# Vision transformer tower with gated retention and soft mixture of experts

A Trainium2 kernel in raw Bass, and a series of changes to it. Each change is traced through the code, then its result is given.

The kernel processes 64 images as 32 pairs in a software pipeline: step `i` embeds and mixes pair `i`, normalises pair `i - 1`, and builds the routing of pair `i - 2`. The sync engine loads `x_sb` and stores `h2` and the combine weights to DRAM, while the tensor, vector and scalar engines hand PSUM banks to each other, and SBUF buffers also to and from GpSimd, through counting semaphores. A second phase runs 32 expert units through a ring of six weight slots, and the last phase combines the expert outputs with the stored `h2`. The weight slots, the early staging buffers and the late buffers share one SBUF region, so semaphore waits must separate their uses in time.

## The inputs

The reference program's inputs, by name, type and shape:

~~~text
x: float32 [64, 3, 224, 224]
L0_tok_W: float32 [192, 768]
L0_attn_log_slope: float32 [12]
L0_attn_Wq: float32 [192, 192]
L0_attn_Wk: float32 [192, 192]
L0_attn_Wv: float32 [192, 192]
L0_attn_Wo: float32 [192, 192]
L0_attn_Wg1: float32 [192, 16]
L0_attn_Wg2: float32 [16, 192]
L0_attn_ln_w: float32 [192]
L0_attn_ln_b: float32 [192]
L0_ffn_slots: float32 [64, 192]
L0_ffn_scale: float32 [64]
L0_ffn_fc1_weight: float32 [64, 192, 768]
L0_ffn_fc1_bias: float32 [64, 768]
L0_ffn_fc2_weight: float32 [64, 768, 192]
L0_ffn_fc2_bias: float32 [64, 192]
L0_ffn_norm_weight: float32 [192]
~~~

## The kernel

This version passes the check below. Parts that the changes do not touch are left out, as marked.

~~~python
from contextlib import ExitStack
import concourse.bass as bass
from concourse import mybir
F32 = mybir.dt.float32
F32R = mybir.dt.float32r
ALU = mybir.AluOpType
ACT = mybir.ActivationFunctionType
AX = mybir.AxisListType.X
NB, C_IN, IMG, PATCH = 64, 3, 224, 16
GRID = IMG // PATCH
TOK = GRID * GRID
T = TOK // 2
PT = 2 * TOK
NP = NB // 2
D = 192
KP = PATCH * PATCH * C_IN // 128
G = D // 2
H = 12
HD = D // H
HG = H // 2
RANK = 16
ZL, ZT = 32, 64
ZK = ZT + RANK
S = 64
F = 768
FH = F // 2
FJ = F // 128
NU = S // 2
RING = 6
TURNS, REST = NU // RING, NU % RING
assert RING % 2 == 0 and REST % 2 == 0
DEEP = 4
REGION = 34704
EARLY = 4
STAGE_AT = 4 * 24832
SLOT = 3 * F + 2 * FJ * D
READY = (NU - RING, NU - REST, NU)
Y2 = 3
assert RING % Y2 == 0
BANK = 512
EPS = 1e-5
ORDER = [(0, 0), (0, 1), (1, 0), (1, 1)]
PAIRS = HG // 2
SC_AT = 2
V_AT = (4, 2)
LT_AT = 256
def vit_tower(nc, xT, W, Wq, Wk, Wv, Wo, Wg1, Wg2, log_slope, row_slope, ln_w, ln_b, slots, scale, fc1, fc1b, fc2, fc2b,
              norm_w, out):
    h2_dram = nc.dram_tensor("h2_dram", [NP, T, 4, D], F32, kind="Internal").ap()
    comb_dram = nc.dram_tensor("comb_dram", [NP, 128, TOK], F32, kind="Internal").ap()
    y2_dram = nc.dram_tensor("y2_dram", [S, 2, NP, D], F32, kind="Internal").ap()
    y2_rows = y2_dram.rearrange("(u s) a p d -> u (s a p) d", s=2)
    out_v = out.rearrange("b t d -> (b t) d").rearrange("(p x m) d -> p m x d", x=4, m=T)
    with ExitStack() as ctx:
        def sb(name, shape):
            return ctx.enter_context(nc.sbuf_tensor(name, shape, F32))
        def sb_r(name, shape):
            return ctx.enter_context(nc.sbuf_tensor(name, shape, F32R))
        def sem(name):
            return ctx.enter_context(nc.semaphore(name))
        ps = ctx.enter_context(nc.psum_tensor("ps", [128, 8, BANK], F32))
# ... lines 62 to 69 left out
        def placer(at):
            at = [at]
            def place(name, shape, dtype=F32):
                size = 4
                for n in shape[1:]:
                    size *= n
                t = nc.alloc_sbuf_tensor_at(name, shape, dtype, offset=at[0])
                at[0] += -(-size // 32) * 32
                assert at[0] <= region_at + 4 * fence.shape[1], (name, at[0] - region_at)
                return t
            return place
# ... lines 81 to 89 left out
        qm = place("qm", [G, 2, 2, PT])
        zs, gw = place("zs", [ZK, PT], F32R), place("gw", [ZK, D], F32R)
        kts = place("kts", [T, 2, D])
        wvh, wvl = place("wvh", [128, 2, D], F32R), place("wvl", [128, 2, D], F32R)
        qs, qd = place("qs", [G, 2, 2, T]), place("qd", [G, 2, 2, T])
        state = place("state", [G, 4, G])
        vpad = place("vpad", [T, 4, H * 32])
        dec = place("dec", [T, H, T])
        gt = place("gt", [G, 2, PT])
        p_sb = place("p_sb", [T, 2, 2, HG * T])
        place = placer(region_at + STAGE_AT)
        wst = place("wst", [128, KP, D])
        wqst, wkst, gst = place("wqst", [128, 2, D + RANK]), place("wkst", [128, 2, D]), place("gst", [ZK, D])
        sl, slq = place("sl", [S, D]), place("slq", [S, D])
        bst = place("bst", [128, F])
        wvst = place("wvst", [128, 2, D])
        dist, steps = place("dist", [T, T]), place("steps", [G, T])
        place = placer(region_at)
        w1v, w2v = [], []
        hg = place("hg", [128, F])
        hgT = place("hgT", [128, FJ, 128])
        y2st = place("y2st", [128, Y2, D])
        for n in range(RING):
            if n == EARLY:
                place = placer(region_at + STAGE_AT)
            w1v.append(place(f"w1v{n}", [128, 3, F]))
            w2v.append(place(f"w2v{n}", [128, 2, FJ, D]))
        slot_at = [region_at + 4 * (2 * F + Y2 * D + n * SLOT) for n in range(EARLY)]
        place = placer(slot_at[REST])
        y2r = place("y2r", [128, NP, D])
        place = placer(slot_at[EARLY - 1] + 4 * SLOT)
        cbuf, h2r = place("cbuf", [128, DEEP, TOK]), place("h2r", [T, DEEP, 4, D])
        place = placer(region_at + STAGE_AT)
        y2b = place("y2b", [128, DEEP, D])
        res, o_sb = place("res", [T, DEEP, 4, D]), place("o_sb", [T, DEEP, 4, D])
        og = sb("og", [G, 2, PT])
        hb = sb("hb", [T, 4, D])
        t2 = sb("t2", [T, 4, D])
        gn = sb("gn", [T, 4, D])
        sq = sb("sq", [T, 4, D])
        h2 = sb("h2", [T, 4, D])
        xn = sb("xn", [T, 4, D])
        tokT = sb("tokT", [G, 2, PT])
        wo = sb("wo", [G, 2, D])
        slT = sb("slT", [G, 2, S])
        mask, parity = sb("mask", [G, HG]), sb("parity", [G, 2])
        slope, rslope = sb("slope", [T, H]), sb("rslope", [G, 2])
        left = sb("left", [T, 1])
        kdec = sb("kdec", [T, H])
        qdec = sb("qdec", [G, 2, T])
        lnw, lnb, nw = sb("lnw", [T, D]), sb("lnb", [T, D]), sb("nw", [T, D])
        slst = sb("slst", [S, 4])
        st1, mv1 = sb("st1", [T, 4, 6]), sb("mv1", [T, 4, 2])
        st2, mv2 = sb("st2", [T, 4, 6]), sb("mv2", [T, 4, 2])
        rstd1, ve1, ve2, ra = sb("rstd1", [T, 4]), sb("ve1", [T, 4]), sb("ve2", [T, 2, 4]), sb("ra", [T, 2, 4])
        rstd2, amp, mur = ra[:, 0], ra[:, 1], sb("mur", [T, 4])
        ss, nra, nrb, nrm, invn, cosc = (sb(n, [T, 4]) for n in ("ss", "nra", "nrb", "nrm", "invn", "cosc"))
        expo = sb("expo", [128, 4, 4])
        ve = sb("ve", [128, DEEP, 4])
        Es = sb("Es", [128, TOK])
        lneg, lsum, lrec = (sb(n, [128, 1]) for n in ("lneg", "lsum", "lrec"))
        DT = sb("DT", [T, 2, 128])
# ... lines 152 to 170 left out
        kt_mm, kts_rdy, s_mm, s_sb = sem("kt_mm"), sem("kts_rdy"), sem("s_mm"), sem("s_sb")
        w_split, tables = sem("w_split"), sem("tables")
        zh_rdy, zl_rdy = sem("zh_rdy"), sem("zl_rdy")
        g_mm, g_sb = sem("g_mm"), sem("g_sb")
        q_mm, q_sb = sem("q_mm"), sem("q_sb")
        v_mm, v_sb = sem("v_mm"), sem("v_sb")
        ht_mm, hb_sb = sem("ht_mm"), sem("hb_sb")
        sc_mm, p_rdy = sem("sc_mm"), sem("p_rdy")
        val_mm, pv_mm, og_sb = sem("val_mm"), sem("pv_mm"), sem("og_sb")
        wo_mm = sem("wo_mm")
        mv1_rdy, rstd1_rdy = sem("mv1_rdy"), sem("rstd1_rdy")
        t1_rdy, t2_rdy = sem("t1_rdy"), sem("t2_rdy")
        mv2_rdy, ra_rdy = sem("mv2_rdy"), sem("ra_rdy")
        ve1_rdy, ve2_rdy, ve4_rdy, nrb_rdy = sem("ve1_rdy"), sem("ve2_rdy"), sem("ve4_rdy"), sem("nrb_rdy")
        mur_rdy = sem("mur_rdy")
        h2_rdy, gn_rdy, xn_rdy, ss_rdy = sem("h2_rdy"), sem("gn_rdy"), sem("xn_rdy"), sem("ss_rdy")
        nra_rdy, nrm_rdy, invn_rdy, cosc_rdy = (sem(n) for n in ("nra_rdy", "nrm_rdy", "invn_rdy", "cosc_rdy"))
        h2_stored = sem("h2_stored")
        tokT_mm, tokT_sb = sem("tokT_mm"), sem("tokT_sb")
        lg_mm, Lt_rdy, lneg_rdy = sem("lg_mm"), sem("Lt_rdy"), sem("lneg_rdy")
        Es_rdy, lrec_rdy = sem("Es_rdy"), sem("lrec_rdy")
        lt_mm, cmx_rdy, Lc_rdy, Ec_rdy = (sem(n) for n in ("lt_mm", "cmx_rdy", "Lc_rdy", "Ec_rdy"))
        csum_rdy, crec_rdy, Cn_rdy = sem("csum_rdy"), sem("crec_rdy"), sem("Cn_rdy")
        dt_mm, DT_sb = sem("dt_mm"), sem("DT_sb")
        y_mm, y_sb, yT_mm, yT_sb = sem("y_mm"), sem("y_sb"), sem("yT_mm"), sem("yT_sb")
        cb_mm, cb_sb, comb_stored = sem("cb_mm"), sem("cb_sb"), sem("comb_stored")
        w_loaded = [sem(f"w_loaded{n}") for n in range(RING)]
        pick_rdy, fc1_mm, gelu_rdy = sem("pick_rdy"), sem("fc1_mm"), sem("gelu_rdy")
        tr_mm, hgT_rdy, fc2_mm, y2st_rdy = (sem(n) for n in ("tr_mm", "hgT_rdy", "fc2_mm", "y2st_rdy"))
        y2_stored = [sem(f"y2_stored{n}") for n in range(Y2)]
        h2r_loaded = [sem(f"h2r_loaded{n}") for n in range(DEEP)]
        y2r_loaded = sem("y2r_loaded")
        cbuf_loaded = [sem(f"cbuf_loaded{n}") for n in range(DEEP)]
        y2b_rdy, cmb_mm, res_rdy = (sem(n) for n in ("y2b_rdy", "cmb_mm", "res_rdy"))
        mv3_rdy, rstd3_rdy = sem("mv3_rdy"), sem("rstd3_rdy")
        nb3_rdy, o_rdy = sem("nb3_rdy"), sem("o_rdy")
        out_stored = [sem(f"out_stored{n}") for n in range(DEEP)]
        def phase1(eng, step):
            step(0, True, False, False, False, True)
            step(1, True, True, False, False, True)
            step(2, True, True, True, False, True)
# ... lines 212 to 224 left out
        def phase3(eng, step):
            for n in range(DEEP):
                step(n, n, 0)
            with eng.Fori(1, NP // DEEP) as w:
                for n in range(DEEP):
                    step(DEEP * w + n, n, w)
        def at_start(w):
            return isinstance(w, int) and w == 0
        block = ctx.enter_context(nc.Block())
        @block.sync
        def _(sp):
# ... lines 236 to 250 left out
            def load_weights(u, n):
                sp.dma_start(w1v[n][:, :, :], fc1[u]).then_inc(w_loaded[n], 16)
                sp.dma_start(w2v[n][:, :, :, :], fc2[u]).then_inc(w_loaded[n], 16)
            def store_h2(j):
                sp.wait_ge(h2_rdy, 4 * j + 4)
                sp.dma_start(h2_dram[j], h2[:, :, :]).then_inc(h2_stored, 16)
            def store_comb(j):
                sp.wait_ge(cb_sb, j + 1)
                sp.dma_start(comb_dram[j], cst[:, :]).then_inc(comb_stored, 16)
            def load_x(i):
                sp.wait_ge(xl_rdy, KP * i)
                sp.dma_start(x_sb[:, :, :], xT[i]).then_inc(x_loaded, 16)
            load_x(1)
            def step(i, d):
                load_x(i + 2)
                if d:
                    store_h2(i - 2)
                    store_comb(i - 2)
            step(0, False)
            sp.wait_ge(k_mm, 2)
            for n in range(EARLY, RING):
                load_weights(n, n)
            step(1, False)
            with sp.Fori(2, NP - 2) as i:
                step(i, True)
            store_h2(NP - 4)
            store_comb(NP - 4)
            sp.wait_ge(hT_mm, 2 * NP)
# ... lines 279 to 291 left out
            def load_comb(p, n):
                sp.dma_start(cbuf[:, n], comb_dram[p]).then_inc(cbuf_loaded[n], 16)
            def load_h2(p, n):
                sp.dma_start(h2r[:, n], h2_dram[p]).then_inc(h2r_loaded[n], 16)
            def slot_step(u, n):
                sp.wait_ge(fc2_mm, u + 1)
                load_weights(u + RING, n)
            with sp.Fori(0, TURNS - 1) as v:
                for n in range(RING):
                    slot_step(RING * v + n, n)
            for n in range(REST):
                slot_step(RING * (TURNS - 1) + n, n)
            sp.wait_ge(h2_stored, 16 * NP)
            sp.wait_ge(comb_stored, 16 * NP)
            for n in range(DEEP):
                load_comb(n, n)
                load_h2(n, n)
            sp.wait_ge(fc2_mm, RING * TURNS - 2)
            for u0, u1 in zip((0,) + READY[:-1], READY):
                for m in range(Y2):
                    sp.wait_ge(y2_stored[m], 16 * ((u1 - m + Y2 - 1) // Y2))
                for a in range(2):
                    rows = slice(64 * a + 2 * u0, 64 * a + 2 * u1)
                    sp.dma_start(y2r[rows, :, :], y2_dram[2 * u0:2 * u1, a]).then_inc(y2r_loaded, 16)
            with sp.Fori(0, NP // DEEP - 1) as w:
                for n in range(DEEP):
                    p = DEEP * w + n
                    sp.wait_ge(cmb_mm, p + 1)
                    load_comb(p + DEEP, n)
                    sp.wait_ge(res_rdy, p + 1)
                    load_h2(p + DEEP, n)
            for n in range(DEEP):
                sp.wait_ge(out_stored[n], 16 * (NP // DEEP))
        @block.gpsimd
        def _(pool):
# ... lines 327 to 343 left out
            pool.wait_ge(dist_st, 3)
            pool.tensor_scalar(dist[:, :], dist[:, :], 0.0, None, ALU.max).then_inc(dist_st, 1)
            def split_x(i, chunks):
                for k in chunks:
                    pool.wait_ge(xh_rdy, 2 * i + k // (KP // 2) + 1)
                    pool.tensor_tensor(xl[:, k], x_sb[:, k], xh[:, k].bitcast(F32), ALU.subtract)\
                        .then_inc(xl_rdy, 1)
# ... lines 351 to 357 left out
            pool.wait_ge(sl_st, 2)
            pool.tensor_scalar(slst[:, 1:2], slst[:, 1:2], EPS, None, ALU.max).then_inc(sl_st, 1)
            def step(i, a, c, d, d_before, more):
                if d:
                    inverse_norms(i - 2)
                if a:
                    pool.wait_ge(hTh_rdy, 2 * i + 1)
                    pool.tensor_tensor(hTl[:, 0], hT[:, 0], hTh[:, 0].bitcast(F32), ALU.subtract)\
                        .then_inc(hTl_rdy[0], 1)
                if c:
                    first_norm(i - 1, 0)
                if d:
                    scaled_tokens(i - 2)
                if c:
                    first_norm(i - 1, 1)
                if a:
                    for g in range(2):
                        pool.wait_ge(q_sb, 2 * i + g + 1)
                        pool.tensor_tensor(qd[:, g], qs[:, g],
                                           qdec[:, g].unsqueeze(1).to_broadcast([G, 2, T]), ALU.mult)\
                            .then_inc(qd_rdy, 1)
                if more:
                    if c:
                        pool.wait_ge(gn_rdy, 4 * i)
                    split_x(i + 1, range(KP))
                if c:
                    token_scales(i - 1)
                if d:
                    combine_weights(i - 2)
            def inverse_norms(j):
                pool.wait_ge(nrm_rdy, j + 1)
                pool.tensor_tensor(invn[:, :], nrm[:, :], expo[0:T, 0], ALU.pow).then_inc(invn_rdy, 1)
            def first_norm(j, x):
                c = slice(2 * x, 2 * x + 2)
                pool.wait_ge(mv1_rdy, 4 * j + 2 * x + 2)
                pool.tensor_tensor(ve1[:, c], mv1[:, c, 1], expo[0:T, 3, c], ALU.add).then_inc(ve1_rdy, 1)
                pool.wait_ge(ve1_rdy, 2 * j + x + 1)
                pool.tensor_tensor(rstd1[:, c], ve1[:, c], expo[0:T, 0, c], ALU.pow).then_inc(rstd1_rdy, 1)
# ... lines 396 to 403 left out
            def scaled_tokens(j):
                pool.wait_ge(ra_rdy, j + 1)
                if not (isinstance(j, int) and j == 0):
                    pool.wait_ge(y_mm, j)
                for t in range(4):
                    pool.tensor_tensor(xn[0:T, t], gn[0:T, t], amp[:, t:t + 1].to_broadcast([T, D]), ALU.mult)\
                        .then_inc(xn_rdy, 1)
            def combine_weights(j):
                pool.wait_ge(crec_rdy, j + 1)
                pool.tensor_tensor(Cn[:, :, :].rearrange("p (k a) s -> p a k s", a=2),
                                   Ec[:, :, :].rearrange("p (a k) s -> p a k s", a=2),
                                   crec[:, :].rearrange("p (a k) -> p a k", a=2).unsqueeze(3)
                                   .to_broadcast([T, 2, 2, S]), ALU.mult).then_inc(Cn_rdy, 1)
            phase1(pool, step)
            pool.wait_ge(bias1_rdy, 2)
# ... lines 419 to 426 left out
                    .then_inc(pick_rdy, 1)
            phase2(pool, slot_step)
            def out_rstd(p, n):
                pool.wait_ge(mv3_rdy, 4 * p + 4)
                pool.tensor_tensor(ve[0:T, n], mv3[:, n, :, 1], expo[0:T, 3], ALU.add).then_inc(ve4_rdy, 1)
                pool.wait_ge(ve4_rdy, p + 1)
                pool.tensor_tensor(rstd3[:, n], ve[0:T, n], expo[0:T, 0], ALU.pow).then_inc(rstd3_rdy, 1)
            def bias(p, n):
                pool.tensor_tensor(y2b[:, n], y2r[:, p], b2[:, :], ALU.add).then_inc(y2b_rdy, 1)
            pool.wait_ge(y2r_loaded, 32 * len(READY))
            for n in range(DEEP):
                bias(n, n)
            with pool.Fori(0, NP // DEEP - 1) as w:
                for n in range(DEEP):
                    p = DEEP * w + n
                    out_rstd(p, n)
                    pool.wait_ge(cmb_mm, p + 1)
                    bias(p + DEEP, n)
            for n in range(DEEP):
                out_rstd(NP - DEEP + n, n)
        @block.scalar
        def _(act):
# ... lines 449 to 457 left out
            def use_table(func):
                act.activation(warm[:, 1:2], warm[:, 0:1], func)
            def round_x(i, k):
                act.wait_ge(x_loaded, 16 * i + 16)
                c = slice(k * KP // 2, (k + 1) * KP // 2)
                act.activation(xh[:, c], x_sb[:, c], ACT.Copy).then_inc(xh_rdy, 1)
            for k in range(2):
                round_x(0, k)
            def step(i, a, c, d, d_before, more):
                if d:
                    second_norm(i - 2)
                if a:
                    turned_h(i, 0)
                if d:
                    act.wait_ge(tokT_mm, i - 1)
                    act.activation(tokT[:, :, :], ps[0:G, 5:7, 0:PT], ACT.Copy).then_inc(tokT_sb, 1)
                if a:
                    use_table(ACT.Silu)
                    turned_h(i, 1)
                if more:
                    for k in range(2):
                        round_x(i + 1, k)
                if a:
                    for g in range(2):
                        act.wait_ge(q_mm, 2 * i + g + 1)
                        act.activation(qm[:, g, 0], ps[0:G, g, 0:PT], ACT.Silu, scale=parity[:, 0:1])
                        act.activation(qm[:, g, 1], ps[0:G, g, 0:PT], ACT.Silu, scale=parity[:, 1:2])
                        second = ps[0:G, g, 0:PT].rearrange("p (a c m) -> p a c m", a=2, c=2)[:, :, 1]
                        act.activation(qs[:, g], second, ACT.Silu).then_inc(q_sb, 1)
                    for row in (0, ZT):
                        act.activation(zs[row:row + RANK, :], ps[G:G + RANK, 1, 0:PT], ACT.Copy).then_inc(zh_rdy, 1)
                    for g in range(2):
                        act.wait_ge(v_mm, 2 * i + g + 1)
                        dst = vpad[:, 2 * g:2 * g + 2].rearrange("p t (j q d) -> p (t j) q d", q=4, d=HD)
                        src = ps[0:T, V_AT[g], 0:2 * D].rearrange("p (j q d) -> p j q d", q=2, d=HD)
                        act.activation(dst[:, :, 0:4:3, :], src, ACT.Silu).then_inc(v_sb, 1)
                    for g in range(2):
                        act.wait_ge(k_mm, 2 * i + g + 1)
                        act.activation(kT[:, g], ps[0:G, g, 0:PT], ACT.Silu).then_inc(k_sb, 1)
                if c:
                    for t in range(4):
                        act.wait_ge(gn_rdy, 4 * (i - 1) + t + 1)
                        act.activation(sq[:, t], gn[0:T, t], ACT.Square, accum_out=ss[:, t:t + 1]).then_inc(ss_rdy, 1)
                if a:
                    if c:
                        act.wait_ge(og_sb, 2 * i)
                    for g in range(2):
                        act.wait_ge(g_mm, 2 * i + g + 1)
                        act.activation(gt[:, g], ps[0:G, g, 0:PT], ACT.Tanh, scale=0.5).then_inc(g_sb, 1)
                if d:
                    use_table(ACT.Exp)
                    exponentials(i - 2)
                    dispatch(i - 2, d_before)
            def second_norm(j):
                act.wait_ge(mur_rdy, j + 1)
                if not (isinstance(j, int) and j == 0):
                    act.wait_ge(h2_stored, 16 * j)
                for t in range(4):
                    act.activation(h2[0:T, t], t2[0:T, t], ACT.Identity, scale=ra[:, 0, t:t + 1],
                                   bias=mur[:, t:t + 1]).then_inc(h2_rdy, 1)
            def turned_h(i, k):
                act.wait_ge(hT_mm, 2 * i + k + 1)
                act.activation(hT[:, k], ps[:, k, 0:PT], ACT.Copy).then_inc(hT_sb, 1)
                act.wait_ge(hT_sb, 2 * i + k + 1)
                act.activation(hTh[:, k], hT[:, k], ACT.Copy).then_inc(hTh_rdy, 1)
            def exponentials(j):
                act.wait_ge(lneg_rdy, j + 1)
                act.activation(Es[:, :], ps[:, 7, LT_AT:LT_AT + TOK], ACT.Exp, bias=lneg[:, 0:1],
                               accum_out=lsum[:, 0:1]).then_inc(Es_rdy, 1)
                act.wait_ge(Lc_rdy, j + 1)
                act.activation(Ec[:, :, :], Lc[:, :, :], ACT.Exp).then_inc(Ec_rdy, 1)
            def dispatch(j, d_before):
                act.wait_ge(dt_mm, j + 1)
                act.activation(DT[:, :, :], ps[0:T, 1, 0:256].rearrange("p (c s) -> p c s", c=2),
                               ACT.Copy).then_inc(DT_sb, 1)
                act.wait_ge(lrec_rdy, j + 1)
                act.wait_ge(y_mm, j + 1)
# ... lines 535 to 537 left out
                act.wait_ge(cb_mm, j + 1)
                act.activation(cst[:, :], ps[:, 4, 0:TOK], ACT.Copy).then_inc(cb_sb, 1)
                act.wait_ge(yT_mm, j + 1)
                for dst, c in ((yT0, slice(0, 2 * S)), (yT1, slice(2 * S, 3 * S))):
                    act.activation(dst[:, :, :].rearrange("x s (a p) -> x a s p", a=2)[:, :, :, j],
                                   ps[:, 7, c].rearrange("x (a s) -> x a s", a=2), ACT.Copy).then_inc(yT_sb, 1)
            phase1(act, step)
            def slot_step(u, n, v):
                act.wait_ge(fc1_mm, u + 1)
                act.activation(hg[:, :].rearrange("p (x f) -> p x f", x=2), ps[:, 0:2, 0:FH], ACT.Gelu)\
                    .then_inc(gelu_rdy, 1)
                if not (isinstance(u, int) and u == 0):
                    store_y2(u - 1, (n - 1) % Y2)
            def store_y2(u, m):
                act.wait_ge(y2st_rdy, u + 1)
                act.dma_start(y2_rows[u], y2st[:, m, :]).then_inc(y2_stored[m], 16)
            phase2(act, slot_step)
            store_y2(NU - 1, (NU - 1) % Y2)
# ... lines 556 to 567 left out
        def _(dve):
# ... lines 569 to 585 left out
            dve.wait_ge(w_split, 2)
            dve.tensor_tensor(wl[:, :, :], wst[:, :, 0:128], wh[:, :, :].bitcast(F32), ALU.subtract).then_inc(w_split, 1)
            dve.tensor_tensor(whl[:, :, 64:128], wst[:, :, 128:D], whl[:, :, 0:64].bitcast(F32), ALU.subtract)\
                .then_inc(w_split, 1)
            dve.wait_ge(loaded, 16 * N_LOADS)
            dve.tensor_copy(wqh[:, :, :], wqst[:, :, :]).then_inc(w_split, 1)
            dve.tensor_copy(wkh[:, :, :], wkst[:, :, :]).then_inc(w_split, 1)
            dve.tensor_copy(gw[:, :], gst[:, :]).then_inc(w_split, 1)
            dve.tensor_copy(wvh[:, :, :], wvst[:, :, :]).then_inc(w_split, 1)
            dve.wait_ge(w_split, 8)
            dve.tensor_tensor(wvl[:, :, :], wvst[:, :, :], wvh[:, :, :].bitcast(F32), ALU.subtract).then_inc(w_split, 1)
            dve.tensor_tensor(wql[:, :, :], wqst[:, :, :], wqh[:, :, :].bitcast(F32), ALU.subtract).then_inc(w_split, 1)
            dve.tensor_tensor(wkl[:, :, :], wkst[:, :, :], wkh[:, :, :].bitcast(F32), ALU.subtract).then_inc(w_split, 1)
            low = slice(ZT, ZK)
            dve.tensor_tensor(gw[low, :], gst[low, :], gw[low, :].bitcast(F32), ALU.subtract).then_inc(w_split, 1)
            dve.tensor_scalar(wo[0:G], wo[0:G], 0.5, None, ALU.mult).then_inc(wo_halved, 1)
            dve.tensor_tensor_reduce(out=slq[:, :], in0=sl[:, :], in1=sl[:, :], scale=1.0, scalar=0.0,
                                     op0=ALU.mult, op1=ALU.add, accum_out=slst[:, 0:1]).then_inc(sl_st, 1)
            dve.wait_ge(sl_st, 3)
            dve.reciprocal(slst[:, 2:3], slst[:, 1:2]).then_inc(sl_st, 1)
            dve.wait_ge(sl_st, 4)
            dve.tensor_scalar(slq[:, :], sl[:, :], slst[:, 2:3], slst[:, 3:4], ALU.mult, ALU.mult)\
                .then_inc(sl_st, 1)
            dve.tensor_copy(bias1[:, :], bst[:, :]).then_inc(bias1_rdy, 1)
            dve.wait_ge(bias1_rdy, 1)
            dve.tensor_tensor(bias1[S:128, :], bst[S:128, :], bias1[S:128, :].bitcast(F32), ALU.subtract)\
                .then_inc(bias1_rdy, 1)
            dve.wait_ge(slT_mm, 1)
# ... lines 614 to 618 left out
            def statistics(j, x):
                dve.wait_ge(wo_mm, 2 * j + x + 1)
                for t in (2 * x, 2 * x + 1):
                    dve.bn_stats(st1[:, t, :], ps[0:T, 2 + x, (t % 2) * D:(t % 2) * D + D])
            def first_norm(j, x):
                statistics(j, x)
                dve.drain()
                for t in (2 * x, 2 * x + 1):
                    dve.bn_aggr(mv1[:, t, :], st1[:, t, :]).then_inc(mv1_rdy, 1)
                dve.wait_ge(mv1_rdy, 4 * j + 2 * x + 2)
                if x == 0 and not (isinstance(j, int) and j == 0):
                    dve.wait_ge(h2_rdy, 4 * j)
                for t in (2 * x, 2 * x + 1):
                    dve.scalar_tensor_tensor(t2[0:T, t], ps[0:T, 2 + x, (t % 2) * D:(t % 2) * D + D],
                                             mv1[:, t, 0:1], lnw[:, :], ALU.subtract, ALU.mult)\
                        .then_inc(t1_rdy, 1)
            def residual(j, x):
                dve.wait_ge(rstd1_rdy, 2 * j + x + 1)
                for t in (2 * x, 2 * x + 1):
                    dve.wait_ge(t1_rdy, 4 * j + t + 1)
                    dve.scalar_tensor_tensor(t2[0:T, t], t2[0:T, t], rstd1[:, t:t + 1], hb[0:T, t],
                                             ALU.mult, ALU.add).then_inc(t2_rdy, 1)
            def residual_statistics(j, x):
                for t in (2 * x, 2 * x + 1):
                    dve.wait_ge(t2_rdy, 4 * j + t + 1)
                    dve.bn_stats(st2[:, t, :], t2[0:T, t])
                dve.drain()
                for t in (2 * x, 2 * x + 1):
                    dve.bn_aggr(mv2[:, t, :], st2[:, t, :]).then_inc(mv2_rdy, 1)
            def tokens(j):
# ... lines 649 to 652 left out
                for t in range(4):
                    dve.scalar_tensor_tensor(gn[0:T, t], t2[0:T, t], mv2[:, t, 0:1], nw[:, :],
                                             ALU.subtract, ALU.mult).then_inc(gn_rdy, 1)
            def token_norms(j):
                dve.wait_ge(ss_rdy, 4 * j + 4)
                dve.wait_ge(ra_rdy, j + 1)
                dve.tensor_tensor(nra[:, :], ss[:, :], amp, ALU.mult).then_inc(nra_rdy, 1)
                dve.wait_ge(nra_rdy, j + 1)
                dve.tensor_tensor(nrb[:, :], nra[:, :], amp, ALU.mult).then_inc(nrb_rdy, 1)
                dve.wait_ge(nrb_rdy, j + 1)
                dve.tensor_scalar(nrm[:, :], nrb[:, :], EPS * EPS, None, ALU.max).then_inc(nrm_rdy, 1)
                dve.scalar_tensor_tensor(mur[:, :], mv2[:, :, 0], -1.0, rstd2, ALU.mult, ALU.mult).then_inc(mur_rdy, 1)
            def cosine_scales(j):
                dve.wait_ge(invn_rdy, j + 1)
                dve.tensor_tensor(cosc[:, :], amp, invn[:, :], ALU.mult).then_inc(cosc_rdy, 1)
            def decay(i, k):
                g, a = ORDER[k]
# ... lines 670 to 677 left out
            def gated(i, g):
                dve.wait_ge(pv_mm, 4 * i + 2 * g + 2)
                dve.wait_ge(g_sb, 2 * i + g + 1)
                dve.scalar_tensor_tensor(og[:, g], gt[:, g], 1.0, ps[0:G, 5 + g, 0:PT],
                                         ALU.add, ALU.mult).then_inc(og_sb, 1)
            def cosines(j):
                dve.wait_ge(lg_mm, j + 1)
                dve.wait_ge(cosc_rdy, j + 1)
                lg = ps[0:T, 7, 0:4 * S].rearrange("p (x s) -> p x s", s=S)
                dve.tensor_tensor(Lt[:, :, :], lg, cosc[:, :].unsqueeze(2).to_broadcast([T, 4, S]),
                                  ALU.mult).then_inc(Lt_rdy, 1)
                dve.wait_ge(Lt_rdy, j + 1)
                dve.reduce_max(cmx[:, :], Lt[:, :, :], AX).then_inc(cmx_rdy, 1)
                dve.wait_ge(cmx_rdy, j + 1)
                dve.tensor_tensor(Lc[:, :, :], Lt[:, :, :], cmx[:, :].unsqueeze(2).to_broadcast([T, 4, S]),
                                  ALU.subtract).then_inc(Lc_rdy, 1)
            def slot_maxima(j):
                dve.wait_ge(lt_mm, j + 1)
                dve.reduce_max(lneg[:, :], ps[:, 7, LT_AT:LT_AT + TOK], AX, negate=True).then_inc(lneg_rdy, 1)
            def sums(j):
                dve.wait_ge(Es_rdy, j + 1)
                dve.reciprocal(lrec[:, :], lsum[:, :]).then_inc(lrec_rdy, 1)
                dve.wait_ge(Ec_rdy, j + 1)
                dve.reduce_sum(csum[:, :], Ec[:, :, :], AX).then_inc(csum_rdy, 1)
                dve.wait_ge(csum_rdy, j + 1)
                dve.reciprocal(crec[:, :], csum[:, :]).then_inc(crec_rdy, 1)
            def step(i, a, c, d, d_before, more):
                if d:
                    token_norms(i - 2)
                if c:
                    first_norm(i - 1, 0)
                    residual(i - 1, 0)
                    residual_statistics(i - 1, 0)
                if a:
                    dve.wait_ge(hTh_rdy, 2 * i + 2)
                    dve.tensor_tensor(hTl[:, 1], hT[:, 1], hTh[:, 1].bitcast(F32), ALU.subtract)\
                        .then_inc(hTl_rdy[1], 1)
                if c:
                    first_norm(i - 1, 1)
                if d:
                    cosine_scales(i - 2)
                    cosines(i - 2)
                if c:
                    residual(i - 1, 1)
                    residual_statistics(i - 1, 1)
                if a:
                    if c:
                        dve.wait_ge(t2_rdy, 4 * i)
                    dve.wait_ge(ht_mm, i + 1)
                    dve.tensor_tensor(hb[:, :, :].rearrange("p (x t) d -> p x t d", x=2),
                                      ps[0:T, 5:7, 0:2 * D].rearrange("p x (t d) -> p x t d", t=2),
                                      lnb[:, :].unsqueeze(1).unsqueeze(1).to_broadcast([T, 2, 2, D]), ALU.add)\
                        .then_inc(hb_sb, 1)
                    dve.wait_ge(zh_rdy, 2 * i + 2)
                    dve.tensor_tensor(zs[ZL:ZL + RANK, :], ps[G:G + RANK, 1, 0:PT], zs[0:RANK, :].bitcast(F32),
                                      ALU.subtract).then_inc(zl_rdy, 1)
                if c:
                    tokens(i - 1)
                if d and not a:
                    slot_maxima(i - 2)
                if a:
                    decay(i, 0)
                    dve.wait_ge(kt_mm, i + 1)
                    dve.tensor_tensor(kts[:, :, :].rearrange("p a (h d) -> p a h d", h=H),
                                      ps[0:T, 5, 0:2 * D].rearrange("p (a h d) -> p a h d", a=2, h=H),
                                      kdec[:, :].unsqueeze(1).unsqueeze(3).to_broadcast([T, 2, H, HD]),
                                      ALU.mult).then_inc(kts_rdy, 1)
                    if d:
                        slot_maxima(i - 2)
                    decay(i, 1)
                    dve.wait_ge(s_mm, i + 1)
                    dve.tensor_tensor(state[:, :, :].rearrange("p x (h d) -> p x h d", h=HG),
                                      ps[0:G, 6, 0:4 * G].rearrange("p (x h d) -> p x h d", x=4, h=HG),
                                      mask[:, :].unsqueeze(1).unsqueeze(3).to_broadcast([G, 4, HG, HD]),
                                      ALU.mult).then_inc(s_sb, 1)
                if d:
                    sums(i - 2)
                if a:
                    decay(i, 2)
                    gated(i, 0)
                    decay(i, 3)
                    gated(i, 1)
            phase1(dve, step)
            def slot_step(u, n, v):
# ... lines 762 to 765 left out
                if not (isinstance(u, int) and u < Y2):
                    dve.wait_ge(y2_stored[m], 16 * (RING // Y2 * v + n // Y2))
                dve.wait_ge(fc2_mm, u + 1)
                dve.tensor_copy(y2st[:, m], ps[:, 4 + n % 2, 0:D]).then_inc(y2st_rdy, 1)
            phase2(dve, slot_step)
# ... lines 771 to 787 left out
            def shift(p, n):
                dve.wait_ge(rstd3_rdy, p + 1)
                dve.scalar_tensor_tensor(nb3[:, n], mv3[:, n, :, 0], -1.0, rstd3[:, n],
                                         ALU.mult, ALU.mult).then_inc(nb3_rdy, 1)
            phase3(dve, out_step)
            shift(NP - 1, DEEP - 1)
        @block.tensor
        def _(pe):
            pe.wait_ge(w_split, 4)
            pe.wait_ge(pick_sum, 1)
            def product(out, hi, lo, x_hi, x_lo, start, stop):
                pe.matmul(out, hi, x_lo, start=start, stop=False)
                pe.matmul(out, lo, x_hi, start=False, stop=False)
                return pe.matmul(out, hi, x_hi, start=False, stop=stop)
            def project(i, g, hi, lo, done, more=0):
                for k in range(2):
                    pe.wait_ge(hTl_rdy[k], i + 1)
                    c = slice(g * G, (g + 1) * G + more)
                    mm = product(ps[0:G + more, g, 0:PT], hi[:, k, c], lo[:, k, c], hTh[:, k], hTl[:, k],
                                 k == 0, k == 1)
                mm.then_inc(done, 1)
            def gate(i):
                pe.wait_ge(k_sb, 2 * i + 2)
                for g in range(2):
                    pe.matmul(ps[0:G, g, 0:PT], gw[:, g * G:(g + 1) * G], zs[:, :], start=True, stop=True)\
                        .then_inc(g_mm, 1)
            def slots_turned():
                pe.wait_ge(ident_st, 2)
                pe.wait_ge(sl_st, 5)
                for k in range(2):
                    mm = pe.transpose(ps[0:G, 7, k * S:(k + 1) * S], slq[:, k * G:(k + 1) * G], ident[0:S, 0:S])
                mm.then_inc(slT_mm, 1)
            def project_out(j, x):
                pe.wait_ge(og_sb, 2 * j + 2)
                for t in (2 * x, 2 * x + 1):
                    for k in range(2):
                        mm = pe.matmul(ps[0:T, 2 + x, (t % 2) * D:(t % 2) * D + D],
                                       og[0:G, k, t * T:(t + 1) * T], wo[0:G, k], start=(k == 0), stop=(k == 1))
                mm.then_inc(wo_mm, 1)
            def embed(i, g, c):
                if c:
                    pe.wait_ge(g_sb, 2 * i - 1 + g)
                for k in range(KP):
                    if g == 0:
                        pe.wait_ge(xl_rdy, KP * i + k + 1)
                        mm = product(ps[:, 0, 0:PT], wh[:, k], wl[:, k], xh[:, k], xl[:, k], k == 0, k == KP - 1)
                    else:
                        pe.matmul(ps[:, 1, 0:PT], whl[:, k], xl[:, k], start=(k == 0), stop=False)
                        mm = pe.matmul(ps[:, 1, 0:PT], whl[:, k], xh[:, k], start=False, stop=(k == KP - 1))
                mm.then_inc(hT_mm, 1)
            def scores(i, k, c):
# ... lines 839 to 895 left out
            def slot_inputs_turned(j):
                pe.wait_ge(y_sb, j + 1)
                pe.transpose(ps[:, 7, 0:2 * S], ysb[:, 0:128], ident[:, :])
                for odd in range(2):
                    mm = pe.matmul(ps[64 * odd:64 * odd + 64, 7, 2 * S:3 * S], ysb[:, 128:D],
                                   ident[:, odd:128:2], start=True, stop=True)
                mm.then_inc(yT_mm, 1)
            def combine_turned(j):
                pe.wait_ge(Cn_rdy, j + 1)
                for k in range(2):
                    mm = pe.transpose(ps[:, 4, k * T:(k + 1) * T], Cn[:, 2 * k:2 * k + 2, :], ident[0:T, 0:T])
                mm.then_inc(cb_mm, 1)
            def token_features(j):
                pe.wait_ge(gn_rdy, 4 * j + 4)
                for t in range(4):
                    for k in range(2):
                        mm = pe.transpose(ps[0:G, 5 + k, t * T:(t + 1) * T], gn[0:T, t, k * G:(k + 1) * G],
                                          ident[0:T, 0:T])
                mm.then_inc(tokT_mm, 1)
# ... lines 915 to 930 left out
            def dispatch_turned(j):
                pe.wait_ge(Es_rdy, j + 1)
                for k in range(2):
                    mm = pe.transpose(ps[0:T, 1, 128 * k:128 * k + 128], Es[:, k * T:(k + 1) * T], ident[:, :])
                mm.then_inc(dt_mm, 1)
# ... lines 936 to 954 left out
            def step(i, a, c, d, d_before, more):
# ... lines 956 to 967 left out
                        pe.wait_ge(tokT_sb, i - 1)
                    h_turned(i, 0)
                if d:
                    logits(i - 2)
                if a:
                    h_turned(i, 1)
                    if at_start(i):
                        pe.wait_ge(loaded, 16 * N_LOADS)
                        pe.wait_ge(w_split, 12)
                        pe.wait_ge(wo_halved, 1)
                        slots_turned()
                    project(i, 0, wqh, wql, q_mm)
                    project(i, 1, wqh, wql, q_mm, more=RANK)
                    if c:
                        pe.wait_ge(t1_rdy, 4 * i - 2)
                    for t in range(4):
                        if t == 0 and d_before:
                            pe.wait_ge(cb_sb, i - 2)
                        for k in range(2):
                            n = slice(t * T, (t + 1) * T)
                            mm = product(ps[0:T, V_AT[t // 2], (t % 2) * D:(t % 2) * D + D],
                                         hTh[:, k, n], hTl[:, k, n], wvh[:, k], wvl[:, k], k == 0, k == 1)
                        if t % 2:
# ... lines 991 to 1031 left out
            def half_of(s, x):
                return s if x == 0 else 1 - s
            def fc2_pair(u, n):
# ... lines 1035 to 1037 left out
                for k in range(FJ):
                    for s in range(2):
                        at = 64 * half_of(s, k // 3)
                        mm = pe.matmul(ps[64 * s:64 * s + 64, 4 + n % 2, 0:D], hgT[:, k, at:at + 64],
                                       w2v[n][:, s, k], start=(k == 0), stop=(k == FJ - 1))
                mm.then_inc(fc2_mm, 1)
            def slot_step(u, n, v):
                start = isinstance(u, int) and u == 0
# ... lines 1046 to 1075 left out
            fc2_pair(NU - 1, (NU - 1) % RING)
            pe.wait_ge(hgT_rdy, NU)
            def out_step(p, n, w):
                pe.wait_ge(cbuf_loaded[n], 16 * w + 16)
# ... lines 1080 to 1089 left out
N_FIRST, N_LOADS = 3, 17
def kernel(**inputs):
# ... lines 1092 to 1095 left out
    x = g["x"].reshape(NP, 2, C_IN, GRID, PATCH, GRID, PATCH).transpose(0, 4, 6, 2, 1, 3, 5)
    def rows(w):
        return np.stack([w[0:128], np.concatenate([w[128:D], w[128:D]])], axis=1)
    arrays = {
# ... lines 1100 to 1124 left out
    for name, a in arrays.items():
        feed[f"in_{name}"] = np.ascontiguousarray(a)
        aps.append(nc.dram_tensor(f"in_{name}", list(a.shape), F32, kind="ExternalInput").ap())
    out = nc.dram_tensor("out", [NB, TOK, D], F32, kind="ExternalOutput").ap()
# ... lines 1129 to 1132 left out
~~~

## The check

Each version is built for the chip and then run in the instruction-level simulator with its race detector on. The run must end, and the outputs must be finite and agree with the reference within bounds. A version can fail by a data race (a PSUM bank conflict among them), a semaphore race, a deadlock, NaN or inf, wrong values, a read of memory that it has not written, or a refusal by the build. The simulator fills memory that was never written with NaN and refuses most reads of bytes that still belong to an earlier tile.

## Change 1, to the kernel above

~~~diff
--- before.py
+++ after.py
@@ -30,7 +30,7 @@
 TURNS, REST = NU // RING, NU % RING
 assert RING % 2 == 0 and REST % 2 == 0
 DEEP = 4
-REGION = 34704
+REGION = 34048
 EARLY = 4
 STAGE_AT = 4 * 24832
 SLOT = 3 * F + 2 * FJ * D
@@ -102,7 +102,7 @@
         wqst, wkst, gst = place("wqst", [128, 2, D + RANK]), place("wkst", [128, 2, D]), place("gst", [ZK, D])
         sl, slq = place("sl", [S, D]), place("slq", [S, D])
         bst = place("bst", [128, F])
-        wvst = place("wvst", [128, 2, D])
+        wvst, wo = place("wvst", [128, 2, D]), place("wo", [G, 2, D])
         dist, steps = place("dist", [T, T]), place("steps", [G, T])
         place = placer(region_at)
         w1v, w2v = [], []
@@ -122,11 +122,11 @@
         place = placer(region_at + STAGE_AT)
         y2b = place("y2b", [128, DEEP, D])
         res, o_sb = place("res", [T, DEEP, 4, D]), place("o_sb", [T, DEEP, 4, D])
-        og = sb("og", [G, 2, PT])
+        og, ogh, ogl = sb("og", [G, 2, PT]), sb_r("ogh", [G, 2, PT]), sb_r("ogl", [G, 2, PT])
+        woh, wol = sb_r("woh", [G, 2, D]), sb_r("wol", [G, 2, D])
         hb = sb("hb", [T, 4, D])
         t2 = sb("t2", [T, 4, D])
         gn = sb("gn", [T, 4, D])
-        sq = sb("sq", [T, 4, D])
         h2 = sb("h2", [T, 4, D])
         xn = sb("xn", [T, 4, D])
         tokT = sb("tokT", [G, 2, PT])
@@ -177,6 +177,7 @@
         ht_mm, hb_sb = sem("ht_mm"), sem("hb_sb")
         sc_mm, p_rdy = sem("sc_mm"), sem("p_rdy")
         val_mm, pv_mm, og_sb = sem("val_mm"), sem("pv_mm"), sem("og_sb")
+        ogh_rdy, ogl_rdy = sem("ogh_rdy"), sem("ogl_rdy")
         wo_mm = sem("wo_mm")
         mv1_rdy, rstd1_rdy = sem("mv1_rdy"), sem("rstd1_rdy")
         t1_rdy, t2_rdy = sem("t1_rdy"), sem("t2_rdy")
@@ -464,6 +465,10 @@
             for k in range(2):
                 round_x(0, k)
             def step(i, a, c, d, d_before, more):
+                if c:
+                    for g in range(2):
+                        act.wait_ge(og_sb, 2 * i - 1 + g)
+                        act.activation(ogh[:, g], og[:, g], ACT.Copy).then_inc(ogh_rdy, 1)
                 if d:
                     second_norm(i - 2)
                 if a:
@@ -495,9 +500,11 @@
                         act.wait_ge(k_mm, 2 * i + g + 1)
                         act.activation(kT[:, g], ps[0:G, g, 0:PT], ACT.Silu).then_inc(k_sb, 1)
                 if c:
+                    if not (isinstance(i, int) and i == 1):
+                        act.wait_ge(h2_stored, 16 * (i - 1))
                     for t in range(4):
                         act.wait_ge(gn_rdy, 4 * (i - 1) + t + 1)
-                        act.activation(sq[:, t], gn[0:T, t], ACT.Square, accum_out=ss[:, t:t + 1]).then_inc(ss_rdy, 1)
+                        act.activation(h2[0:T, t], gn[0:T, t], ACT.Square, accum_out=ss[:, t:t + 1]).then_inc(ss_rdy, 1)
                 if a:
                     if c:
                         act.wait_ge(og_sb, 2 * i)
@@ -598,7 +605,10 @@
             dve.tensor_tensor(wkl[:, :, :], wkst[:, :, :], wkh[:, :, :].bitcast(F32), ALU.subtract).then_inc(w_split, 1)
             low = slice(ZT, ZK)
             dve.tensor_tensor(gw[low, :], gst[low, :], gw[low, :].bitcast(F32), ALU.subtract).then_inc(w_split, 1)
-            dve.tensor_scalar(wo[0:G], wo[0:G], 0.5, None, ALU.mult).then_inc(wo_halved, 1)
+            dve.tensor_scalar(woh[:, :, :], wo[:, :, :], 0.5, None, ALU.mult).then_inc(wo_halved, 1)
+            dve.wait_ge(wo_halved, 1)
+            dve.scalar_tensor_tensor(wol[:, :, :], wo[:, :, :], 0.5, woh[:, :, :].bitcast(F32),
+                                     ALU.mult, ALU.subtract).then_inc(wo_halved, 1)
             dve.tensor_tensor_reduce(out=slq[:, :], in0=sl[:, :], in1=sl[:, :], scale=1.0, scalar=0.0,
                                      op0=ALU.mult, op1=ALU.add, accum_out=slst[:, 0:1]).then_inc(sl_st, 1)
             dve.wait_ge(sl_st, 3)
@@ -705,6 +715,10 @@
                 if d:
                     token_norms(i - 2)
                 if c:
+                    for g in range(2):
+                        dve.wait_ge(ogh_rdy, 2 * i - 1 + g)
+                        dve.tensor_tensor(ogl[:, g], og[:, g], ogh[:, g].bitcast(F32), ALU.subtract)\
+                            .then_inc(ogl_rdy, 1)
                     first_norm(i - 1, 0)
                     residual(i - 1, 0)
                     residual_statistics(i - 1, 0)
@@ -818,11 +832,12 @@
                     mm = pe.transpose(ps[0:G, 7, k * S:(k + 1) * S], slq[:, k * G:(k + 1) * G], ident[0:S, 0:S])
                 mm.then_inc(slT_mm, 1)
             def project_out(j, x):
-                pe.wait_ge(og_sb, 2 * j + 2)
+                pe.wait_ge(ogl_rdy, 2 * j + 2)
                 for t in (2 * x, 2 * x + 1):
                     for k in range(2):
-                        mm = pe.matmul(ps[0:T, 2 + x, (t % 2) * D:(t % 2) * D + D],
-                                       og[0:G, k, t * T:(t + 1) * T], wo[0:G, k], start=(k == 0), stop=(k == 1))
+                        n = slice(t * T, (t + 1) * T)
+                        mm = product(ps[0:T, 2 + x, (t % 2) * D:(t % 2) * D + D],
+                                     ogh[:, k, n], ogl[:, k, n], woh[:, k], wol[:, k], k == 0, k == 1)
                 mm.then_inc(wo_mm, 1)
             def embed(i, g, c):
                 if c:
@@ -974,7 +989,7 @@
                     if at_start(i):
                         pe.wait_ge(loaded, 16 * N_LOADS)
                         pe.wait_ge(w_split, 12)
-                        pe.wait_ge(wo_halved, 1)
+                        pe.wait_ge(wo_halved, 2)
                         slots_turned()
                     project(i, 0, wqh, wql, q_mm)
                     project(i, 1, wqh, wql, q_mm, more=RANK)
~~~

The change splits `og` and `wo` into rounded and residual F32R parts for `project_out`, adds a staged `wo`, shrinks `REGION`, and sends the Square output to `h2` instead of `sq`. Two things are to be checked: whether the scalar engine's wait on `h2_stored` can always be met while `store_h2` follows `load_x`, and whether every use of `wo` reaches the loaded weights while they are intact.

In sync step `i`, `store_h2(i - 2)` stands behind `load_x(i + 2)`, which waits for `xl_rdy` 6(i + 2). GpSimd's `split_x(i + 1, range(KP))` supplies that count in its step `i`, after `gn_rdy` 4i and the `xh_rdy` increments of `round_x(i + 1)`. The scalar engine issues `round_x(i + 1)` and `second_norm(i - 2)`, which raises `h2_rdy` to 4(i - 1), before the Squares' wait for `h2_stored` 16(i - 1). The vector engine's `token_norms(i - 2)` needs `ss_rdy` 4(i - 1), from the Squares of step `i - 1`. Load and store therefore proceed while the Squares wait, and the wait is met.

`wo` is one variable of `vit_tower`, bound first by `place("wo", [G, 2, D])` and then by `sb("wo", [G, 2, D])`. Functions run later all see the second tensor, so the staged one stays idle. `load_weights` fills placed slots ending at 24832 + 2 · 4608 = 34048 floats, the new `REGION`, and cannot touch it. After `dve.wait_ge(loaded, 16 * N_LOADS)`, `woh` and `wol` read it and raise `wo_halved` to 2, which the tensor engine awaits.

Verdict: it passes the check.

Result: the version passed the check.

## Change 2, on top of change 1

~~~diff
--- before.py
+++ after.py
@@ -130,7 +130,6 @@
         h2 = sb("h2", [T, 4, D])
         xn = sb("xn", [T, 4, D])
         tokT = sb("tokT", [G, 2, PT])
-        wo = sb("wo", [G, 2, D])
         slT = sb("slT", [G, 2, S])
         mask, parity = sb("mask", [G, HG]), sb("parity", [G, 2])
         slope, rslope = sb("slope", [T, H]), sb("rslope", [G, 2])
@@ -263,9 +262,10 @@
                 sp.dma_start(x_sb[:, :, :], xT[i]).then_inc(x_loaded, 16)
             load_x(1)
             def step(i, d):
+                if d:
+                    store_h2(i - 2)
                 load_x(i + 2)
                 if d:
-                    store_h2(i - 2)
                     store_comb(i - 2)
             step(0, False)
             sp.wait_ge(k_mm, 2)
~~~

The change drops the separate `sb` allocation of `wo`, leaving the staged one, and issues `store_h2(i - 2)` before `load_x(i + 2)` in the sync step. Two things are to be checked: whether every read of the staged `wo` ends before `load_weights` refills those bytes, and whether `h2_rdy` can reach the count `store_h2` awaits without the `x_sb` load now behind it.

The staged `wo` lies 3680 floats past `STAGE_AT`, inside `w2v4`, which covers floats 2304 to 4608. Its two readers are the vector instructions that write `woh` and `wol`; the second waits for `wo_halved` 1, and completing it makes the count 2. The tensor engine waits for `w_split` 12, which covers the key weights `wkh` and `wkl`, and next to it for `wo_halved` 2, in step 0. The sync engine calls `load_weights(4, 4)` only after `sp.wait_ge(k_mm, 2)`, a count of key products. Both reads have finished by then, and `project_out` takes its weights from `woh` and `wol`, not from `wo`.

`store_h2(i - 2)` waits for `h2_rdy` 4(i - 1), raised by `second_norm(i - 2)` near the head of scalar step `i`, after the `ogh` copies, which need `og_sb` 2i from vector step `i - 1`. `second_norm(i - 2)` needs `mur_rdy` i - 1, which `token_norms(i - 2)` gives after `ss_rdy` 4(i - 1), from scalar step `i - 1`. Steps up to `i - 1` round and split pairs up to `i`, whose data came from `load_x(i)` in sync step `i - 2`. Pair `i + 2` is first rounded in scalar step `i + 1`, so the delayed load blocks nothing that the store needs.

Verdict: it passes the check.

Result: the version passed the check.

## Change 3, on top of change 2

~~~diff
--- before.py
+++ after.py
@@ -262,10 +262,9 @@
                 sp.dma_start(x_sb[:, :, :], xT[i]).then_inc(x_loaded, 16)
             load_x(1)
             def step(i, d):
+                load_x(i + 2)
                 if d:
                     store_h2(i - 2)
-                load_x(i + 2)
-                if d:
                     store_comb(i - 2)
             step(0, False)
             sp.wait_ge(k_mm, 2)
~~~

The change moves `load_x(i + 2)` back ahead of `store_h2(i - 2)` in the sync engine's step. Two things are to be checked: whether `xl_rdy` can reach the count `load_x` awaits without progress from the scalar engine's wait on `h2_stored`, and whether each `store_h2` has read `h2` before the Square activations overwrite it.

`load_x(i + 2)` waits for `xl_rdy` 6(i + 2), six increments per pair, and GpSimd splits pair `i + 1` in its step `i`. That loop needs `xh_rdy` up to 2(i + 1) + 2 and `gn_rdy` 4i. The scalar engine's step issues `round_x(i + 1)` well before the Squares' wait on `h2_stored`. The vector engine raises `gn_rdy` in `tokens(i - 1)`; ahead of it, `token_norms(i - 2)` waits for `ss_rdy` 4(i - 1), which the Squares of step `i - 1` supplied. Neither count depends on the blocked Squares, so the load issues and the store follows.

Before the Squares of step `i`, the scalar engine waits for `h2_stored` 16(i - 1), the full count of stores 0 to `i - 2`. Store `i - 1` cannot add to it early, since it needs `h2_rdy` 4i from `second_norm(i - 1)`, issued in step `i + 1`. A DMA reaches its full 16 only after its data has landed, so `h2` has been read. Step 1 skips the wait because no store precedes it. Afterwards `second_norm(i - 1)` waits for `mur_rdy` i, which follows `ss_rdy` 4i, so Squares finish before the rewrite.

Verdict: it passes the check.

Result: the version passed the check.

## Change 4, to the kernel above

~~~diff
--- before.py
+++ after.py
@@ -34,7 +34,7 @@
 EARLY = 4
 STAGE_AT = 4 * 24832
 SLOT = 3 * F + 2 * FJ * D
-READY = (NU - RING, NU - REST, NU)
+PARTS = ((0, DEEP), (DEEP, 3 * DEEP), (3 * DEEP, NP))
 Y2 = 3
 assert RING % Y2 == 0
 BANK = 512
@@ -199,7 +199,7 @@
         tr_mm, hgT_rdy, fc2_mm, y2st_rdy = (sem(n) for n in ("tr_mm", "hgT_rdy", "fc2_mm", "y2st_rdy"))
         y2_stored = [sem(f"y2_stored{n}") for n in range(Y2)]
         h2r_loaded = [sem(f"h2r_loaded{n}") for n in range(DEEP)]
-        y2r_loaded = sem("y2r_loaded")
+        y2r_loaded = [sem(f"y2r_loaded{n}") for n in range(len(PARTS))]
         cbuf_loaded = [sem(f"cbuf_loaded{n}") for n in range(DEEP)]
         y2b_rdy, cmb_mm, res_rdy = (sem(n) for n in ("y2b_rdy", "cmb_mm", "res_rdy"))
         mv3_rdy, rstd3_rdy = sem("mv3_rdy"), sem("rstd3_rdy")
@@ -306,13 +306,11 @@
             for n in range(DEEP):
                 load_comb(n, n)
                 load_h2(n, n)
-            sp.wait_ge(fc2_mm, RING * TURNS - 2)
-            for u0, u1 in zip((0,) + READY[:-1], READY):
-                for m in range(Y2):
-                    sp.wait_ge(y2_stored[m], 16 * ((u1 - m + Y2 - 1) // Y2))
+            for m in range(Y2):
+                sp.wait_ge(y2_stored[m], 16 * ((NU - m + Y2 - 1) // Y2))
+            for (p0, p1), there in zip(PARTS, y2r_loaded):
                 for a in range(2):
-                    rows = slice(64 * a + 2 * u0, 64 * a + 2 * u1)
-                    sp.dma_start(y2r[rows, :, :], y2_dram[2 * u0:2 * u1, a]).then_inc(y2r_loaded, 16)
+                    sp.dma_start(y2r[64 * a:64 * a + 64, p0:p1, :], y2_dram[:, a, p0:p1, :]).then_inc(there, 16)
             with sp.Fori(0, NP // DEEP - 1) as w:
                 for n in range(DEEP):
                     p = DEEP * w + n
@@ -433,9 +431,11 @@
                 pool.tensor_tensor(rstd3[:, n], ve[0:T, n], expo[0:T, 0], ALU.pow).then_inc(rstd3_rdy, 1)
             def bias(p, n):
                 pool.tensor_tensor(y2b[:, n], y2r[:, p], b2[:, :], ALU.add).then_inc(y2b_rdy, 1)
-            pool.wait_ge(y2r_loaded, 32 * len(READY))
+            pool.wait_ge(y2r_loaded[0], 32)
             for n in range(DEEP):
                 bias(n, n)
+            for there in y2r_loaded[1:]:
+                pool.wait_ge(there, 32)
             with pool.Fori(0, NP // DEEP - 1) as w:
                 for n in range(DEEP):
                     p = DEEP * w + n
~~~

The change reloads `y2r` in ranges of image pairs, each with its own semaphore, after all `y2_dram` stores, instead of in row ranges as slots finish. Two things are to be checked: whether the `y2_stored` waits ensure that the matmuls have finished with the weight slots under `y2r`, and whether each `bias` call runs only after both DMAs of its range have landed.

`y2r` starts at `slot_at[REST]` with `REST` 2 and holds 32 · 192 = 6144 floats, covering slot 2 and the first 1536 floats of slot 3. Those slots last hold units 26 and 27; the final two `load_weights` calls go to slots 0 and 1. The sync engine waits for 11, 11 and 10 stores on the three `y2_stored` semaphores, all 32 units. `store_y2(31, ...)` waits for `y2st_rdy` 32, and the copy giving that count waits for `fc2_mm` 32. By the Trainium skill's "TensorE: Matmul & The Clock Gate", matmuls complete in program order, and `fc2_pair(NU - 1, ...)` closes the phase, so every weight read is finished.

Each range of `PARTS` has its own semaphore and two DMAs, `a` 0 and 1, adding 16 each. GpSimd waits for 32 on the first before `bias` of pairs 0 to 3. It waits for 32 on both others before the loop, which calls `bias(p + DEEP, n)` for pairs 4 to 31. Since 32 is each semaphore's total, no other transfer can supply it, and both halves of the partitions are present.

Verdict: it passes the check.

Result: the version passed the check.

## Change 5, on top of change 1

~~~diff
--- before.py
+++ after.py
@@ -127,10 +127,10 @@
         hb = sb("hb", [T, 4, D])
         t2 = sb("t2", [T, 4, D])
         gn = sb("gn", [T, 4, D])
+        sq = sb("sq", [T, D])
         h2 = sb("h2", [T, 4, D])
         xn = sb("xn", [T, 4, D])
         tokT = sb("tokT", [G, 2, PT])
-        wo = sb("wo", [G, 2, D])
         slT = sb("slT", [G, 2, S])
         mask, parity = sb("mask", [G, HG]), sb("parity", [G, 2])
         slope, rslope = sb("slope", [T, H]), sb("rslope", [G, 2])
~~~

The change adds a `[T, D]` buffer `sq` and removes the separate `sb` allocation of `wo`, so that the name refers to the staged tensor. Two things are to be checked: whether the staged `wo` is fully read into `woh` and `wol` before `load_weights` refills its bytes, and whether the remaining allocations fit in SBUF with `sq` added.

With the later binding gone, `wo` names the staged tensor, 3680 floats past `STAGE_AT` and 384 floats long. `w2v4` spans floats 2304 to 4608 of the same place, so `load_weights(4, 4)` overwrites it. The vector engine writes `woh` and raises `wo_halved` to 1; the `wol` instruction waits for that 1, reads `wo` again, and raises the count to 2. In step 0 the tensor engine waits for `w_split` 12, which covers `wkh` and `wkl`, and beside it for `wo_halved` 2. The sync engine issues `load_weights(4, 4)` after `sp.wait_ge(k_mm, 2)`, and `k_mm` counts products with those key weights. Both reads end before the refill, and `project_out` takes its weights from `woh` and `wol`, not from `wo`.

The removed `sb("wo", [G, 2, D])` took 2 · 192 · 4 = 1536 bytes per partition. The added `sb("sq", [T, D])` takes 192 · 4 = 768. The total falls by 768 bytes below that of the version it starts from, which builds, and `REGION` is unchanged. `sq` receives no writes in this diff, since the Squares keep `h2` as output, so no new ordering is needed.

Verdict: it passes the check.

Result: the version passed the check.

## Change 6, on top of change 1

~~~diff
--- before.py
+++ after.py
@@ -130,7 +130,6 @@
         h2 = sb("h2", [T, 4, D])
         xn = sb("xn", [T, 4, D])
         tokT = sb("tokT", [G, 2, PT])
-        wo = sb("wo", [G, 2, D])
         slT = sb("slT", [G, 2, S])
         mask, parity = sb("mask", [G, HG]), sb("parity", [G, 2])
         slope, rslope = sb("slope", [T, H]), sb("rslope", [G, 2])
@@ -715,10 +714,6 @@
                 if d:
                     token_norms(i - 2)
                 if c:
-                    for g in range(2):
-                        dve.wait_ge(ogh_rdy, 2 * i - 1 + g)
-                        dve.tensor_tensor(ogl[:, g], og[:, g], ogh[:, g].bitcast(F32), ALU.subtract)\
-                            .then_inc(ogl_rdy, 1)
                     first_norm(i - 1, 0)
                     residual(i - 1, 0)
                     residual_statistics(i - 1, 0)
~~~

The change removes the separate `sb` allocation of `wo` and the vector engine's loop that computes `ogl` from `og` and `ogh`. Two things are to be checked: whether the staged `wo` is read into `woh` and `wol` before `load_weights` refills its bytes, and whether `ogl` is written and `ogl_rdy` reaches the count that `project_out` awaits.

The name `wo` now means the staged tensor, which lies under `w2v4`. The vector engine reads it for `woh` and `wol`, raising `wo_halved` to 2. The tensor engine awaits that 2 in step 0 beside `pe.wait_ge(w_split, 12)`, before the key products, and the sync engine refills the bytes only after `sp.wait_ge(k_mm, 2)`. This place holds.

The deleted loop held the writes of `ogl` and the increments of `ogl_rdy`, two per pair. The scalar engine still fills `ogh`, but `ogl_rdy` stays at 0. `project_out(0, 0)` waits for `ogl_rdy` 2, so the tensor engine stops there and `wo_mm` stays 0. In step 1 the vector engine reaches `first_norm(0, 0)`, whose `statistics` waits for `wo_mm` 1. Without it, `mv1_rdy` never reaches the 2 that GpSimd's `first_norm(0, 0)` needs before `split_x(2, ...)`. `xl_rdy` then cannot reach 18, and `load_x(3)` holds the sync engine. The unwritten `ogl` would also be read by `product`, but the wait stands in front of those matmuls. The kernel cannot end.

Verdict: it deadlocks.

Result: the version deadlocked.

~~~text
DeadlockException: Deadlock detected!
simulate(): machine quiescent with 60 timeline(s) still parked — deadlock:
  core 0 I-143: parked on SemWait { wait: SyncWait { sync_type: semaphore, id: 120, ant_name: Some("xl_rdy"), wait_mode: sem_ge_imm, wait_value: Some(18), wait_reg: None }, receive_overhead_ns: 0 }
  core 0 I-1592: parked on SemWait { wait: SyncWait { sync_type: semaphore, id: 151, ant_name: Some("wo_mm"), wait_mode: sem_ge_imm, wait_value: Some(1), wait_reg: None }, receive_overhead_ns: 7 }
  core 0 I-1593: parked on DeviceAcquire { device: Engine { engine: DVE, component: WAIT_STAGE }, role: OTHER, parts: DeviceParts { mask: 65535, mode: 0 } }
  core 0 I-1594: parked on DeviceAcquire { device: Engine { engine: DVE, component: WAIT_STAGE }, role: OTHER, parts: DeviceParts { mask: 65535, mode: 0 } }
[cut]
~~~

## Change 7, on top of change 5

~~~diff
--- before.py
+++ after.py
@@ -500,11 +500,9 @@
                         act.wait_ge(k_mm, 2 * i + g + 1)
                         act.activation(kT[:, g], ps[0:G, g, 0:PT], ACT.Silu).then_inc(k_sb, 1)
                 if c:
-                    if not (isinstance(i, int) and i == 1):
-                        act.wait_ge(h2_stored, 16 * (i - 1))
                     for t in range(4):
                         act.wait_ge(gn_rdy, 4 * (i - 1) + t + 1)
-                        act.activation(h2[0:T, t], gn[0:T, t], ACT.Square, accum_out=ss[:, t:t + 1]).then_inc(ss_rdy, 1)
+                        act.activation(sq[:, :], gn[0:T, t], ACT.Square, accum_out=ss[:, t:t + 1]).then_inc(ss_rdy, 1)
                 if a:
                     if c:
                         act.wait_ge(og_sb, 2 * i)
~~~

The change sends the output of the four Square activations to the one `[T, D]` buffer `sq` instead of `h2`, and removes their wait on `h2_stored`. Two things are to be checked: whether successive Squares may overwrite `sq` without a wait between them, and whether the remaining waits still keep `second_norm` from writing `h2` before its previous store has finished.

In scalar step 1 the loop issues four Squares, each writing all of `sq[:, :]`. Before Square `t` the engine waits for `gn_rdy` `t + 1`. Those increments come from the vector engine's `tokens(0)`, whose loop writes the four `gn` rows with no wait inside it, so `gn_rdy` 2 can be present before the first Square has started. Each Square increments `ss_rdy`, but the scalar engine waits on no `ss_rdy` count between them.

Nothing thus tells the second Square that the first has finished writing `sq`. The Trainium skill's "ScalarE: Activation LUTs" states that back-to-back ACTIVATEs overlap, so issue order alone is not such a signal. The race detector refuses the second write over the first, at `t` 0 and 1 of step 1. The values used later do not depend on it: the elements of `sq` are scratch, and the sums go to separate columns of `ss`.

At the second place, `second_norm(j)` keeps `act.wait_ge(h2_stored, 16 * j)`, the full count of stores 0 to `j - 1`. The Squares no longer write `h2`, so that place holds; the kernel fails on `sq`.

Verdict: it fails with a data race.

Result: the version failed with a data race.

~~~text
RaceCondition: Single-core race (core 0)
WRITE(sq) without proper synchronization with prior op WRITE(sq) which is Activation instruction #60, but this WRITE is only synchronized with Activation instructions through #55.
Prior Instruction I-962 : ACT Activation wait:S[gn_rdy]>=1 out=[dt.float32@sq_set:[[192, 98], [1, 192]], dt.float32@ss_set:[[4, 98], [1, 1]]] in=[dt.float32@gn_set:[[768, 98], [1, 192]], 0, 1, 0] func=ActivationFunctionType.Square  update:S[ss_rdy]++1
Current Instruction I-964 : ACT Activation wait:S[gn_rdy]>=2 out=[dt.float32@sq_set:[[192, 98], [1, 192]], dt.float32@ss_set+1:[[4, 98], [1, 1]]] in=[dt.float32@gn_set+192:[[768, 98], [1, 192]], 0, 1, 0] func=ActivationFunctionType.Square  update:S[ss_rdy]++1
~~~

## Change 8, on top of change 2

~~~diff
--- before.py
+++ after.py
@@ -262,10 +262,9 @@
                 sp.dma_start(x_sb[:, :, :], xT[i]).then_inc(x_loaded, 16)
             load_x(1)
             def step(i, d):
+                load_x(i + 2)
                 if d:
                     store_h2(i - 2)
-                load_x(i + 2)
-                if d:
                     store_comb(i - 2)
             step(0, False)
             sp.wait_ge(k_mm, 2)
@@ -832,12 +831,11 @@
                     mm = pe.transpose(ps[0:G, 7, k * S:(k + 1) * S], slq[:, k * G:(k + 1) * G], ident[0:S, 0:S])
                 mm.then_inc(slT_mm, 1)
             def project_out(j, x):
-                pe.wait_ge(ogl_rdy, 2 * j + 2)
+                pe.wait_ge(og_sb, 2 * j + 2)
                 for t in (2 * x, 2 * x + 1):
                     for k in range(2):
-                        n = slice(t * T, (t + 1) * T)
-                        mm = product(ps[0:T, 2 + x, (t % 2) * D:(t % 2) * D + D],
-                                     ogh[:, k, n], ogl[:, k, n], woh[:, k], wol[:, k], k == 0, k == 1)
+                        mm = pe.matmul(ps[0:T, 2 + x, (t % 2) * D:(t % 2) * D + D],
+                                       og[0:G, k, t * T:(t + 1) * T], wo[0:G, k], start=(k == 0), stop=(k == 1))
                 mm.then_inc(wo_mm, 1)
             def embed(i, g, c):
                 if c:
@@ -989,7 +987,7 @@
                     if at_start(i):
                         pe.wait_ge(loaded, 16 * N_LOADS)
                         pe.wait_ge(w_split, 12)
-                        pe.wait_ge(wo_halved, 2)
+                        pe.wait_ge(wo_halved, 1)
                         slots_turned()
                     project(i, 0, wqh, wql, q_mm)
                     project(i, 1, wqh, wql, q_mm, more=RANK)
~~~

The change puts `load_x` back ahead of `store_h2`, returns `project_out` to single matmuls on `og` and `wo`, and lowers the tensor engine's `wo_halved` wait to 1. Two things are to be checked: whether the `h2_stored` wait before the Squares can be met in the new order, and whether `wo` holds the halved weights whenever `project_out` reads it.

`load_x(i + 2)` needs `xl_rdy` 6(i + 2), which `split_x(i + 1, ...)` raises once `round_x(i + 1)` has run. The scalar engine issues that rounding before the Squares' `h2_stored` wait, so `store_h2(i - 2)` still gets its turn. The first place holds.

The staged `wo` begins 1152 + 416 + 384 + 3 · 192 + 768 + 384 = 3680 floats past `STAGE_AT` and ends at 4064. `w1v4` takes floats 0 to 2304 there and `w2v4` 2304 to 4608, so `wo` lies inside `w2v4`. The sync engine issues `load_weights(4, 4)` once `k_mm` is 2. `project_out(0, 0)` now reads `wo` after `og_sb` 2. `gated(0, 1)` gives that count after `g_sb` 2, whose `gate` follows `k_sb` 2 and hence `k_mm` 2. The read thus comes after the event that releases the refill, and no wait orders it against the `w2v4` transfer: a data race between the matmul and the DMA.

A second fault concerns values: the 0.5 goes into `woh`, and `wo` itself is never halved. The race strikes as soon as the first matmul reads `wo`, before any output exists.

Verdict: it fails with a data race.

Result: the version failed with a data race.

~~~text
RaceCondition: Single-core race (core 0)
READ(wo_84) without proper synchronization with prior op WRITE(w2v4_99) that updates w_loaded4 to 32, but this READ only waited on w_loaded4 >= 0. The prior op is SDMA packets on HWDGE queue of SP (qSPDynamicHW) engines 0,1,2,3,4,5,6,7,8,9,10,11,12,13,14,15 (#24 on engine 0).
Prior Instruction I-139 :  SP DMACopy out=[dt.float32@w2v4_99_set:[[2304, 128], [1, 2304]]] in=[dt.float32@in_fc2_set+1179648:[[2304, 128], [1, 2304]]] queue=qSPDynamicHW mode=Copy oob_is_err=True cce_op=AluOpType.bypass single_packet=False ant_dge_precooked=True  update:S[w_loaded4]+=16
[cut]
~~~
